# Two-layer transformer encoder with attention and top-2 routed experts

A Trainium2 kernel in raw Bass, and a series of changes to it. Each change is traced through the code, then its result is given.

The kernel runs two layers; in each, attention over 4096 tokens goes in 16 steps of 256 tokens as a software pipeline, in which each compute engine's `body(i, p)` works on neighbouring steps, and routing, expert tiles and a combine follow. TensorE does projections and scores into PSUM banks, ScalarE does evictions and exponentials, VectorE does norms, maxima, masked key copies and low halves, GpSimd does powers and differences, and the sync engine issues DMAs. `Signal` counts a fixed number of increments per step and `wait_step` turns a step into a threshold, while `Chain` numbers single instructions on `pre_dve` and `rr_dve`. Layer 1's `w2` expert weights are staged in `stage` and split into halves by the `between_*` hooks during layer 0's attention, and the last half in `route_dve`. The same `stage` columns later hold `ra`, `rb`, `rsm` and the `yb` buffers, so semaphores must part these uses.

## The inputs

The reference program's inputs, by name, type and shape:

~~~text
x: float32 [64, 64, 128]
ctx_1024: float32 [64, 64, 128]
mask_1x1xSxS2_ik0: int32 [1, 1, 64, 64]
mask_BxSxS2_ik1: int32 [64, 64, 64]
L0_xattn_w_q: float32 [128, 128]
L0_xattn_w_k: float32 [128, 128]
L0_xattn_w_v: float32 [128, 128]
L0_xattn_w_o: float32 [128, 128]
L0_ffn_w_router: float32 [8, 128]
L0_ffn_w1: float32 [128, 2048]
L0_ffn_w2: float32 [2048, 128]
L1_xattn_wq_kernel: float32 [128, 128]
L1_xattn_wq_bias: float32 [128]
L1_xattn_wk_kernel: float32 [128, 128]
L1_xattn_wk_bias: float32 [128]
L1_xattn_wv_kernel: float32 [128, 128]
L1_xattn_wv_bias: float32 [128]
L1_xattn_wo_kernel: float32 [128, 128]
L1_xattn_wo_bias: float32 [128]
L1_ffn_router_w: float32 [8, 128]
L1_ffn_w1: float32 [8, 128, 512]
L1_ffn_w2: float32 [8, 512, 128]
~~~

## The kernel

This version passes the check below. Parts that the changes do not touch are left out, as marked.

~~~python
import numpy as np
import concourse.bass as bass
from concourse import mybir
from contextlib import ExitStack
F32, F16, BF16 = mybir.dt.float32, mybir.dt.float16, mybir.dt.bfloat16
I32, U32 = mybir.dt.int32, mybir.dt.uint32
ALU, ACT, AX = mybir.AluOpType, mybir.ActivationFunctionType, mybir.AxisListType
B, S, D, H = 64, 64, 128, 16
HD = D // H
P = 128
T = B * S
NT = T // P
SB = 4
ST_TOK = SB * S
STEPS = B // SB
PAIRS = SB // 2
G = 4
HPG = H // G
HP = H // 2
STACK = 4
E = 8
FF = (256, 512)
FT = tuple(f // P for f in FF)
SLOT_TILES = 72
FU = 8
ROW = D + 2
CAP = T + P
SPARE_TILE = E * CAP
YROWS = 2 * T
LN_UP = 512.0
W_UP = 2.0 ** 13
DOWN = 2.0 ** -21
MASKED = -(2.0 ** 60)
class Signal:
    def __init__(self, sem, per):
        self.sem, self.per = sem, per
    def after(self, n, k=None):
        return n * self.per + (self.per if k is None else k)
def build(nc, a, out):
    ctx = ExitStack()
    with ctx:
        def sb(name, shape, dt=F32):
            return ctx.enter_context(nc.sbuf_tensor(name, shape, dt))
        def ps(name):
            return ctx.enter_context(nc.psum_tensor(name, [P, 512], F32))
        def sem(name):
            return ctx.enter_context(nc.semaphore(name))
        def signal(name, per=1):
            return Signal(sem(name), per)
        slots_dram = [nc.dram_tensor(f"slots{l}", [SPARE_TILE + P, ROW], F32, kind="Internal").ap() for l in range(2)]
        y_dram = [nc.dram_tensor(f"experts_out{l}", [YROWS, D], F32, kind="Internal").ap() for l in range(2)]
# ... lines 52 to 62 left out
        base8 = cst[:, P + 4 + E + SLOT_TILES + 2:]
        spare = cst[:, P + 4 + E + SLOT_TILES:P + 4 + E + SLOT_TILES + 2]
        cstb = sb("cstb", [P, 5 * P + HP * P], BF16)
        ident_b = cstb[:, 0:P]
# ... lines 67 to 69 left out
        sel_b = cstb[0:3 * H, 5 * P:].rearrange("r (h m) -> r h m", h=HP)
        stage = sb("stage", [P, 4096])
        wq = [[sb(f"wq{l}{s}", [P, D], F16) for s in range(2)] for l in range(2)]
        wk = [[sb(f"wk{l}{s}", [P, D], F16) for s in range(2)] for l in range(2)]
# ... lines 74 to 79 left out
        NCOL = 19
# ... lines 81 to 103 left out
        nat = sb("nat", [P, 2, 2 * ST_TOK], F16)
        kq = [sb(f"kq{p}", [P, G, 2 * ST_TOK], F16) for p in range(2)]
        pick = sb("pick", [P, 4, G, STACK, 32], F16)
        kbd = [sb(f"kbd{p}", [P, G, SB, HPG, S], F16) for p in range(2)]
        cd_hi = sb("cd_hi", [P, SB, 2, S], F16)
        cd_lo = sb("cd_lo", [P, SB, 2, S], F16)
# ... lines 110 to 114 left out
        nmt = sb("nmt", [3 * H, ST_TOK], BF16)
        p_f = sb("p_f", [P, HP, ST_TOK])
        attn_f = kbd[0][:, :, :, :, :].rearrange("p g b h t -> p (g b h t)").bitcast(F32)[:, 0:8 * D].rearrange("p (n d) -> p n d", d=D)
        cst_f = kbd[1][:, :, :, :, :].rearrange("p g b h t -> p (g b h t)").bitcast(F32)[:, 0:(5 + HP) * P]
        p_rows = p_f[0:3, :, :].rearrange("p h t -> p (h t)").rearrange("p (n d) -> p n d", d=D)
        bias_row, brow_t = p_rows[:, 0:4], p_rows[:, 4:8]
        brow_parts = [p_rows[:, 8:12], p_rows[:, 12:16], p_rows[:, 8:12]]
# ... lines 122 to 136 left out
        slot_one = sb("slot_one", [P, PAIRS, 2, E])
        slot_f = sb("slot_f", [P, PAIRS, 2])
        slot_u = [sb(f"slot_u{p}", [P, PAIRS, 2], U32) for p in range(2)]
        ra = stage[:, 0:256].rearrange("p (t e) -> p t e", e=E)
        rb = stage[:, 256:512].rearrange("p (t e) -> p t e", e=E)
        rsm = stage[:, 1280:1280 + 8 * NT].rearrange("p (k t) -> p k t", t=NT)
        gate = sb("gate", [P, 2, NT])
        cnt = sb("cnt", [P, 8, E])
        cnt_i = sb("cnt_i", [P, E], I32)
        tcmp, tadd = (p_f[:, :, :].rearrange("p h t -> p (h t)")[:, c:c + SLOT_TILES * E].rearrange("p (i e) -> p i e", e=E)
                      for c in (0, SLOT_TILES * E))
        texp = sb("texp", [P, SLOT_TILES])
        texp_i = sb("texp_i", [P, SLOT_TILES], I32)
        first = sb("first", [P, SLOT_TILES])
        first_i = sb("first_i", [P, SLOT_TILES], I32)
        run_i = sb("run_i", [P, E], I32)
        xs = [sb(f"xs{p}", [P, ROW]) for p in range(FU)]
        xs_hi = [sb(f"xs_hi{p}", [P, P], F16) for p in range(2)]
        xs_lo = [sb(f"xs_lo{p}", [P, P], F16) for p in range(2)]
        hf = [p_f[:, 2 * p:2 * p + 2, :].rearrange("p h t -> p (h t)") for p in range(2)]
        h_hi = [p_hi[:, 2 * p:2 * p + 2, :].rearrange("p h t -> p (h t)") for p in range(2)]
        h_lo = [p_lo[:, 2 * p:2 * p + 2, :].rearrange("p h t -> p (h t)") for p in range(2)]
        ys = [p_f[:, 4 + p // 2, (p % 2) * D:(p % 2 + 1) * D] for p in range(FU)]
        dst = sb("dst", [P, FU], U32)
        YT, YB = 4, 3
        yb = [stage[:, p * 2 * YT * D:(p + 1) * 2 * YT * D].rearrange("p (t k d) -> p t k d", k=2, d=D) for p in range(YB)]
        fill = sb("fill", [P, ROW])[:, :]
        W01 = ctx.enter_context(nc.psum_tensor("W01", [P, 1024], F32))
        W = [W01[:, 0:512], W01[:, 512:1024], ps("W2"), ps("W3")]
        SC = [ps(f"SC{i}") for i in range(2)]
        SCT = [ps(f"SCT{i}") for i in range(2)]
        ld = {k: sem("ld_" + k) for k in ("ctx", "x", "cst", "attn", "bias", "m0", "m1")}
        N_FFW = 5
        ld_ffw = [sem(f"ld_ffw{i}") for i in range(N_FFW)]
        pre_dve = sem("pre_dve")
        pre_act = sem("pre_act")
# ... lines 173 to 177 left out
        rs1 = signal("rs1")
        xt_mm = signal("xt_mm")
        xt_hi = signal("xt_hi")
        xt_lo = signal("xt_lo")
        kq_mm = signal("kq_mm")
        kq_hi = signal("kq_hi")
        kq_lo = signal("kq_lo")
        sk_mm = signal("sk_mm", G)
        sk_ev = signal("sk_ev", G)
        kb_v = signal("kb_v", 3 * G // 2)
        kb_a = signal("kb_a", G // 2)
        cdup = signal("cdup", 2)
        v_mm = signal("v_mm")
        vh = signal("vh", 2)
        vl = signal("vl", 2)
        s_mm = signal("s_mm", 4)
        mx = signal("mx", 4)
        nms = signal("nms", 4)
        nt_mm = signal("nt_mm")
        nt_ev = signal("nt_ev")
# ... lines 198 to 243 left out
        NCH = NT // YT
        CTX, WQ, WK, WV, WO, WR, W1, W2 = 0, (1, 8), (2, 9), (3, 10), (4, 11), (5, 12), (6, 13), (7, 14)
        BQ, BK, BV, BO = 15, 16, 17, 18
        ESC, KAPV, OSC, RSC, GSC, HS, YSC, BKS, BQS, BOS = range(10)
        class Chain:
            def __init__(self, eng, sm):
                self.eng, self.sem, self.n = eng, sm, 0
            def __call__(self, ins):
                ins.then_inc(self.sem, 1)
                self.n += 1
                return self.n
            def wait(self, n=None):
                self.eng.wait_ge(self.sem, self.n if n is None else n)
        mark = {}
        def wait_step(eng, sig, l, j, k=None):
            if isinstance(j, int):
                j = min(j, STEPS - 1)
                if l * STEPS + j < 0:
                    return
            eng.wait_ge(sig.sem, sig.after(l * STEPS + j, k))
        def apart(eng):
            eng.sem_inc(passed, 1)
        def steps(eng, body, between=None):
            for i in range(6):
                body(i, i % 2)
                if between:
                    between(i)
            with eng.Fori(6, STEPS - 3, 2) as i:
                body(i, 0)
                body(i + 1, 1)
            for i in range(STEPS - 2, STEPS + 5):
                body(i, i % 2)
                if between:
                    between(i)
        def in_range(j):
            return not isinstance(j, int) or 0 <= j < STEPS
# ... lines 280 to 282 left out
        def prologue_sync(sp):
# ... lines 284 to 288 left out
            sp.dma_start(x[:, :, :], a["x"].rearrange("(t p) d -> p t d", p=P)).then_inc(ld["x"], 16)
            sp.dma_start(stage[:, 0:2048], w_dram[0, "w1"]).then_inc(ld_ffw[0], 16)
            sp.dma_start(stage[:, 2048:4096].rearrange("p (k d) -> p k d", d=D), w_dram[0, "w2"]).then_inc(ld_ffw[1], 16)
            sp.wait_ge(pre_pe, NT // 4)
            sp.dma_start(stage2.rearrange("p (e h) -> p e h", e=E), w_dram[1, "w1"]).then_inc(ld_ffw[2], 16)
            sp.wait_ge(pre_dve, mark["ffw_lo", 1])
            sp.dma_start(stage[:, :].rearrange("p (k d) -> p k d", d=D), w_dram[1, "w2"]).then_inc(ld_ffw[3], 16)
            sp.wait_ge(pre_dve, mark["ffw_lo", 2])
            sp.dma_start(mask1, a["mask1"].rearrange("(t p) k -> p t k", p=P)).then_inc(ld["m1"], 16)
            sp.wait_ge(pre_dve, mark["fill"])
            for l in range(2):
                sp.dma_start(slots_dram[l][SPARE_TILE:SPARE_TILE + P, :], fill).then_inc(filled, 16)
        def prologue_act_loads(act):
            act.dma_start(cst[:, :], a["const_f32"]).then_inc(ld["cst"], 16)
# ... lines 303 to 309 left out
        def amax_of(c, col, src):
            return c(nc.vector.tensor_reduce(amax[:, col:col + 1], src, AX.XY if len(src.shape) > 2 else AX.X, ALU.max,
                                             apply_absolute_value=True))
        def scales(c, cols):
            lo, hi = cols
            c(nc.vector.tensor_scalar(pw[:, lo:hi].bitcast(I32), amax[:, lo:hi].bitcast(I32), 0x7F800000, None, ALU.bitwise_and))
            c.wait()
            c(nc.vector.tensor_scalar(pw[:, lo:hi], pw[:, lo:hi], 2.0 ** -6 if lo == CTX else 2.0 ** -14, None, ALU.max))
            c.wait()
            if lo == CTX:
                c(nc.vector.tensor_tensor(pw[:, WQ[1]:WO[1] + 1], pw[:, WQ[1]:WO[1] + 1], pw[:, BQ:BO + 1], ALU.max))
                c.wait()
            c(nc.vector.reciprocal(scl[:, lo:hi], pw[:, lo:hi]))
            c.wait()
            c(nc.vector.tensor_scalar(scl[:, lo:hi], scl[:, lo:hi], W_UP, None, ALU.mult))
            c.wait()
        ATTN_W = [(w, l, n + 4 * l, c) for l in range(2) for n, (w, c) in enumerate(((wq, WQ), (wk, WK), (wv, WV), (wo, WO)))]
        FFW = [(w1, 0, W1, stage[:, 0:2048]), (w2, 0, W2, stage[:, 2048:4096]), (w1, 1, W1, stage2), (w2, 1, W2, stage[:, :])]
        HI_DONE = NT // 4 + 8 + 2 + 1
        def dst_src(w, l, s, n):
            src = attn_f[:, n, :]
            return w[l][s][:, :], src
        def prologue_dve(dve):
# ... lines 333 to 339 left out
            mark["zeroed"] = c.n
            c.wait()
            for p in range(2):
                for h2 in range(2):
# ... lines 344 to 373 left out
            for l in range(2):
                dve.wait_ge(pre_act, NT // 4 + 8 + l + 1)
                c(nc.vector.scalar_tensor_tensor(out=wr[l][1][:, :], in0=rt_f[:, l, :], scalar=scl[:, WR[l]:WR[l] + 1],
                                                 in1=wr[l][0][:, :], op0=ALU.mult, op1=ALU.subtract))
            c.wait()
            eye = ident.rearrange("p (g x) -> p g x", g=G)
            for b_, blocks in enumerate(((0, 1), (2,), (0, 2), (1,))):
                for k in blocks:
                    c(nc.vector.tensor_copy(pick[:, b_, :, k, :], eye))
            for l in range(2):
                def col(k, l=l):
                    return der[:, l, k:k + 1]
                def product(k, xs_, f, l=l):
                    c(nc.vector.tensor_tensor(col(k), xs_[0], xs_[1], ALU.mult))
                    c.wait()
                    for y in xs_[2:]:
                        c(nc.vector.tensor_tensor(col(k), col(k), y, ALU.mult))
                        c.wait()
                    c(nc.vector.tensor_scalar(col(k), col(k), f, None, ALU.mult))
                    c.wait()
                pc = {k: pw[:, v:v + 1] for k, v in (("c", CTX), ("q", WQ[l]), ("k", WK[l]), ("v", WV[l]), ("o", WO[l]), ("r", WR[l]))}
                sc_ = {k: scl[:, v:v + 1] for k, v in (("c", CTX), ("q", WQ[l]), ("k", WK[l]), ("v", WV[l]), ("o", WO[l]))}
# ... lines 396 to 404 left out
            for n, (i, k) in enumerate(((0, BQS), (1, BKS), (3, BOS))):
                dstb, t3 = bias3[:, n, :], brow_t[:, i, :]
                part = brow_parts[0][:, i, :]
                c(nc.vector.tensor_scalar(part, bias_row[:, i, :], der[0:3, 1, k:k + 1], None, ALU.mult))
                c.wait()
                for r in range(3):
                    c(nc.vector.tensor_copy(dstb, part))
                    c.wait()
                    if r == 0:
                        c(nc.vector.tensor_scalar(t3, dstb, ident[0:3, 0:1], None, ALU.mult))
                    else:
                        c(nc.vector.scalar_tensor_tensor(out=t3, in0=dstb, scalar=ident[0:3, r:r + 1], in1=t3,
                                                         op0=ALU.mult, op1=ALU.add))
                    c.wait()
                    if r < 2:
                        nxt = brow_parts[r + 1][:, i, :]
                        c(nc.vector.tensor_tensor(nxt, part, dstb, ALU.subtract))
                        c.wait()
                        part = nxt
                c(nc.vector.tensor_copy(dstb, t3))
            dve.wait_ge(ld["m0"], 32)
            c(nc.vector.tensor_scalar(biasn0[:, :], mask0[:, :], 0.0, MASKED, ALU.is_equal, ALU.mult))
            mark["biasn0"] = c.n
            c.wait()
            mark["attn_ready"] = c.n
            c(nc.vector.memset(fill, 0.0))
            c.wait()
            c(nc.vector.tensor_copy(fill[:, D:ROW], spare))
            mark["fill"] = c.n
            mark["pre_dve"] = c.n
            c.wait()
            return c
        def between_dve(dve, c, i):
            if i == 0:
                for n in range(2):
                    w, l, col, src = FFW[n]
                    dve.wait_ge(ld_ffw[n], 16)
                    amax_of(c, col[l], src)
                mark["ffw_amax", 0] = c.n
            if i in (STEPS - 2, STEPS - 1):
                n = 2 + i - (STEPS - 2)
                w, l, col, src = FFW[n]
                dve.wait_ge(ld_ffw[n], 16)
                amax_of(c, col[l], src)
                mark["ffw_amax", 1] = c.n
            if i in (1, STEPS):
                l = int(i == STEPS)
                dve.wait_ge(pre_pool, 3 + l)
                scales(c, (W1[l], W2[l] + 1))
                mark["ffw_scale", l] = c.n
                p1, p2 = pw[:, W1[l]:W1[l] + 1], pw[:, W2[l]:W2[l] + 1]
                c(nc.vector.tensor_scalar(der[:, l, GSC:GSC + 1], p1, 1.0 / (LN_UP * W_UP), None, ALU.mult))
                c(nc.vector.tensor_scalar(der[:, l, HS:HS + 1], scl[:, W1[l]:W1[l] + 1], 2.0 ** -7, None, ALU.mult))
                c(nc.vector.tensor_tensor(der[:, l, YSC:YSC + 1], p1, p2, ALU.mult))
                c.wait()
                c(nc.vector.tensor_scalar(der[:, l, YSC:YSC + 1], der[:, l, YSC:YSC + 1], 2.0 ** 7 / W_UP ** 2, None, ALU.mult))
            if i in (2, 3, STEPS + 1, STEPS + 5):
                n = {2: 0, 3: 1, STEPS + 1: 2, STEPS + 5: 3}[i]
                w, l, col, src = FFW[n]
                dve.wait_ge(pre_act, HI_DONE + n + 1)
                c(nc.vector.scalar_tensor_tensor(out=w[l][1][:, :], in0=src, scalar=scl[:, col[l]:col[l] + 1],
                                                 in1=w[l][0][:, :], op0=ALU.mult, op1=ALU.subtract))
                mark["ffw_lo", n] = c.n
        def between_pool(pool, i):
            if i in (0, STEPS - 1):
                l = int(i > 0)
                pool.wait_ge(pre_dve, mark["ffw_amax", l])
                cols = slice(W1[l], W2[l] + 1)
                nc.gpsimd.partition_all_reduce(amax[:, cols], amax[:, cols], P, bass.bass_isa.ReduceOp.absmax).then_inc(pre_pool, 1)
        def between_act(act, i):
            n = {2: 0, 3: 1, STEPS + 1: 2, STEPS + 2: 3}.get(i)
            if n is not None:
                w, l, col, src = FFW[n]
                act.wait_ge(pre_dve, mark["ffw_scale", l])
                nc.scalar.activation(w[l][0][:, :], src, ACT.Copy, scale=scl[:, col[l]:col[l] + 1]).then_inc(pre_act, 1)
        def mask1_dve(dve, c):
            dve.wait_ge(ld["m1"], 16)
            c(nc.vector.tensor_scalar(biasn1[:, :, :], mask1.rearrange("p (t k) -> p t k", k=S), 0.0, MASKED, ALU.is_equal, ALU.mult))
            mark["biasn1"] = c.n
# ... lines 484 to 500 left out
        def prologue_act(act):
# ... lines 502 to 513 left out
            mark["pre_act"] = c.n
            c.wait()
        def prologue_pe(pe):
            pe.wait_ge(ld["ctx"], 16)
# ... lines 518 to 528 left out
        def tok(j):
            return j * ST_TOK, j * PAIRS
        LOGITS = slice(ST_TOK, ST_TOK + PAIRS * E)
        RANKS = slice(LOGITS.stop, LOGITS.stop + (PAIRS + 1) * E)
        def attn_pe(pe, l):
            def scores(j, p, u):
                hf_, pair = u // 2, u % 2
                bank = SC[pair]
                if u >= 2:
                    wait_step(pe, mx, l, j, u - 1)
                else:
                    wait_step(pe, mx, l, j - 1, u + 3)
                wait_step(pe, kb_v, l, j, 3 * (hf_ + 1))
                wait_step(pe, kb_a, l, j, hf_ + 1)
                msk = biasn0[:, :] if l == 0 else biasn1[:, j * PAIRS + pair, :]
                nc.tensor.matmul(bank[:, :].rearrange("p (h k) -> p h k", k=S), ident_b,
                                 msk.unsqueeze(1).to_broadcast([P, 8, S]), start=True, stop=True)
                for gl in range(2):
                    g = 2 * hf_ + gl
                    for b2 in range(2):
                        b = 2 * pair + b2
                        last = nc.tensor.matmul(
                            bank[b2 * S:(b2 + 1) * S, gl * 256:(gl + 1) * 256].rearrange("p (h k) -> p h k", k=S),
                            kq[p][:, g, ST_TOK + b * S:ST_TOK + (b + 1) * S],
                            kbd[p][:, g, b], start=False, stop=True, skip_group_check=True)
                last.then_inc(s_mm.sem, 1)
            def transposed_scores(j, p, u):
                bank = SCT[u % 2]
                if u >= 2:
                    wait_step(pe, ex, l, j, 2 * (u - 1))
                else:
                    wait_step(pe, ex, l, j - 1, 2 * (u + 3))
                if u == 0:
                    wait_step(pe, nt_ev, l, j)
                if l == 0:
                    msk = biast0[:, :].unsqueeze(1).to_broadcast([S, 2 * SB, S])
                    o_ = bank[:, :].rearrange("p (r q) -> p r q", q=S)
                else:
                    msk = biast1[:, bass.ds(j * ST_TOK, ST_TOK)].unsqueeze(1).to_broadcast([S, 2, ST_TOK])
                    o_ = bank[:, :].rearrange("p (r q) -> p r q", r=2)
                apart(pe)
                nc.tensor.matmul(o_, dup_b, msk, start=True, stop=True)
                for v in range(2):
                    hp = 2 * u + v
                    g, hh = hp // 2, hp % 2
                    for b in range(SB):
                        nc.tensor.matmul(bank[:, v * ST_TOK + b * S:v * ST_TOK + (b + 1) * S],
                                         kbd[p][:, g, b, 2 * hh:2 * hh + 2].rearrange("p h k -> p (h k)"),
                                         kq[p][:, g, ST_TOK + b * S:ST_TOK + (b + 1) * S], start=False, stop=True,
                                         skip_group_check=True)
                    last = nc.tensor.matmul(bank[:, v * ST_TOK:(v + 1) * ST_TOK], sel_b[:, hp, :], nmt[:, :],
                                            start=False, stop=True, skip_group_check=True)
                last.then_inc(st_mm.sem, 1)
# ... lines 582 to 614 left out
            def stack(j, g):
                if g == 0:
                    wait_step(pe, kq_lo, l, j)
                if g >= 2:
                    wait_step(pe, sk_ev, l, j, g - 1)
                elif g == 1:
                    wait_step(pe, xr, l, j - 3)
                    wait_step(pe, top, l, j - 4)
                    wait_step(pe, ranked, l, j - 5, 2)
                for w in range(2):
                    o_ = W[2 + g % 2][:, w * ST_TOK:(w + 1) * ST_TOK]
                    last = proj(o_, [(pick[:, 2 * w + s_, g].rearrange("p k x -> p (k x)"), nat[:, s_, w * ST_TOK:(w + 1) * ST_TOK])
                                     for s_ in range(2)])
                last.then_inc(sk_mm.sem, 1)
            def body(i, p):
# ... lines 630 to 666 left out
                if in_range(i - 1):
                    transposed_scores(i - 1, q, 2)
                if in_range(i + 1):
                    wait_step(pe, ln1, l, i + 1)
                    wait_step(pe, sk_ev, l, i, 3)
                    transposes(W[2], lambda t: xn[:, t, :], xt_mm)
                if in_range(i):
                    scores(i, p, 0)
                    scores(i, p, 1)
                if in_range(i):
                    wait_step(pe, sk_ev, l, i)
                else:
                    wait_step(pe, xr, l, i - 3)
                    wait_step(pe, top, l, i - 4)
                    wait_step(pe, ranked, l, i - 5, 2)
                if in_range(i - 4):
                    wait_step(pe, hot, l, i - 4)
                    for t, parts in enumerate(([(upper_b, 0)], [(upper_b, 1), (ones_b, 0)], [(ones_b, 0), (ones_b, 1)])):
                        last = proj(W[3][:, RANKS.start + t * E:RANKS.start + (t + 1) * E],
# ... lines 686 to 693 left out
                if in_range(i - 2):
                    wait_step(pe, ot_lo, l, i - 2)
                    for t in range(2):
                        h_, l_ = o_hi[:, t * P:(t + 1) * P], o_lo[:, t * P:(t + 1) * P]
                        last = proj(W[3][:, t * D:(t + 1) * D], [(h_, wo[l][0][:, :]), (h_, wo[l][1][:, :]), (l_, wo[l][0][:, :])])
                        if l == 1:
                            last = nc.tensor.matmul(W[3][:, t * D:(t + 1) * D], ones_b[0:3, :], bias3[:, 2, :], start=False, stop=True,
                                                    skip_group_check=True)
                    last.then_inc(oo_mm.sem, 1)
                if in_range(i - 1):
                    transposed_scores(i - 1, q, 3)
                if in_range(i):
                    scores(i, p, 2)
                    scores(i, p, 3)
                if in_range(i + 1):
                    wait_step(pe, xt_lo, l, i + 1)
                    keys_queries(i + 1)
            wait_step(pe, ln1, l, 0)
            transposes(W[2], lambda t: xn[:, t, :], xt_mm)
            wait_step(pe, xt_lo, l, 0)
            keys_queries(0)
            steps(pe, body)
        def attn_act(act, l):
            def exponentials(j, g):
                wait_step(act, st_mm, l, j, g + 1)
                if g == 0:
                    wait_step(act, pv_mm, l, j - 1)
                wait_step(act, pl, l, j - 1, g + 1)
                src = SCT[g % 2][:, :].rearrange("p (h q) -> p h q", h=2)
                nc.scalar.activation(p_f[:, 2 * g:2 * g + 2, :], src, ACT.Exp, scale=der[:, l, ESC:ESC + 1]).then_inc(ex.sem, 1)
                nc.scalar.activation(p_hi[:, 2 * g:2 * g + 2, :], src, ACT.Exp, scale=der[:, l, ESC:ESC + 1]).then_inc(ex.sem, 1)
            def stack(j, p, g):
                wait_step(act, sk_mm, l, j, g + 1)
                if g == 0:
                    wait_step(act, st_mm, l, j - 2)
                nc.scalar.activation(kq[p][:, g, :], W[2 + g % 2][:, :], ACT.Copy).then_inc(sk_ev.sem, 1)
            def last_head(j, p, g):
                wait_step(act, sk_ev, l, j, g + 2)
                nc.scalar.activation(kbd[p][:, g:g + 2, :, 3, :], kq[p][:, g:g + 2, 0:ST_TOK].rearrange("p g (b k) -> p g b k", k=S), ACT.Copy,
                                     scale=headmask[:, 3:4]).then_inc(kb_a.sem, 1)
            def context_twice(j):
                wait_step(act, v_mm, l, j - 1)
# ... lines 736 to 746 left out
            def body(i, p):
                if in_range(i - 1):
                    wait_step(act, nt_mm, l, i - 1)
                    wait_step(act, st_mm, l, i - 2)
                    nc.scalar.activation(nmt[:, :], W[0][0:3 * H, 0:P].bitcast(BF16), ACT.Copy).then_inc(nt_ev.sem, 1)
                if in_range(i):
                    context_twice(i)
                if in_range(i - 1):
                    exponentials(i - 1, 0)
                if in_range(i):
                    stack(i, p, 0)
                    stack(i, p, 1)
                    last_head(i, p, 0)
                if in_range(i - 2):
                    wait_step(act, ot_mm, l, i - 2)
                    wait_step(act, oo_mm, l, i - 3)
                    nc.scalar.activation(o_hi[:, :], W[0][:, 0:ST_TOK], ACT.Identity, bias=bv_col[:, l:l + 1]).then_inc(ot_hi.sem, 1)
                if in_range(i - 1):
                    exponentials(i - 1, 1)
                if in_range(i - 3):
                    wait_step(act, rt_mm, l, i - 3)
                    wait_step(act, lg_mm, l, i - 4)
                    nc.scalar.activation(r_hi[:, :], W[1][:, 0:ST_TOK], ACT.Copy, scale=LN_UP).then_inc(rt_hi.sem, 1)
                if in_range(i):
                    stack(i, p, 2)
                    stack(i, p, 3)
                    last_head(i, p, 2)
                if in_range(i - 1):
                    exponentials(i - 1, 2)
# ... lines 776 to 792 left out
        def attn_dve(dve, l, pre):
            def stats(sig, which, src, l_, j):
# ... lines 795 to 797 left out
                for t in range(2):
                    dve.wait_ge(sig.sem, sig.after(l * STEPS + j, t + 1))
                    apart(dve)
                    nc.vector.bn_aggr(mv[:, which, t, :], stat[:, which, t, :]).then_inc(sig.sem, 1)
                dve.wait_ge(sig.sem, sig.after(l * STEPS + j, 4))
                nc.vector.tensor_scalar(ve[:, which, :], mv[:, which, :, 1], 1e-5, None, ALU.add).then_inc(sig.sem, 1)
            def norm(sig, rsig, which, src, dst_, l_, j):
                wait_step(dve, rsig, l, j)
                for t in range(2):
                    nc.vector.tensor_scalar(dst_(t), src(t), mv[:, which, t, 0:1], rs[:, which, t:t + 1],
                                            ALU.subtract, ALU.mult).then_inc(sig.sem, 1)
            def ln1_stats(j):
                stats(ln1, 0, lambda t: x[:, j * PAIRS + t, :], l, j)
            def ln1_norm(j):
                wait_step(dve, xt_mm, l, j - 1)
                norm(ln1, rs1, 0, lambda t: x[:, j * PAIRS + t, :], lambda t: xn[:, t, :], l, j)
            def lo_of(out_, in0, s_, in1, sig, op0=ALU.mult):
                nc.vector.scalar_tensor_tensor(out=out_, in0=in0, scalar=s_, in1=in1, op0=op0, op1=ALU.subtract).then_inc(sig.sem, 1)
            def x_halves(j):
                wait_step(dve, xt_hi, l, j)
                lo_of(x_lo[:, :], W[2][:, 0:ST_TOK], LN_UP, x_hi[:, :], xt_lo)
            def largest(j, u):
                wait_step(dve, s_mm, l, j, u + 1)
                nc.vector.tensor_reduce(nmax[:, u % 2, 8 * (u // 2):8 * (u // 2) + 8],
                                        SC[u % 2][:, :].rearrange("p (h k) -> p h k", k=S), AX.X, ALU.max,
                                        negate=True).then_inc(mx.sem, 1)
            def heads_apart(j, p, g):
                wait_step(dve, sk_ev, l, j, g + 2)
                for h in range(3):
                    nc.vector.tensor_scalar(kbd[p][:, g:g + 2, :, h, :], kq[p][:, g:g + 2, 0:ST_TOK].rearrange("p g (b k) -> p g b k", k=S), headmask[:, h:h + 1], None,
                                            ALU.mult).then_inc(kb_v.sem, 1)
            def sums(j):
                wait_step(dve, pv_mm, l, j)
                for b2 in range(2):
                    nc.vector.reciprocal(rden[rows_of[b2], :, :], num[b2][:, :, :, HD]).then_inc(pvn.sem, 1)
            def outputs(j, b2):
                if b2 == 0:
                    wait_step(dve, ot_mm, l, j - 1)
                wait_step(dve, pvn, l, j, b2 + 1)
# ... lines 837 to 844 left out
                lo_of(nat[:, 1, :], W[2][:, :], DOWN, nat[:, 0, :], kq_lo)
            def body(i, p):
                if in_range(i - 3):
                    j = i - 3
                    wait_step(dve, rt_mm, l, j - 1)
                    wait_step(dve, kept, l, j - 1)
                    norm(ln2, rs2, 1, lambda t: x[:, j * PAIRS + t, :], lambda t: xn2[:, t, :], l, j)
                if in_range(i + 1):
                    ln1_stats(i + 1)
                if in_range(i):
                    heads_apart(i, p, 0)
                if in_range(i - 2):
                    wait_step(dve, ot_hi, l, i - 2)
                    lo_of(o_lo[:, :], W[0][:, 0:ST_TOK], bv_col[:, l:l + 1], o_hi[:, :], ot_lo, ALU.add)
                if in_range(i - 4):
                    wait_step(dve, chosen, l, i - 4)
                    wait_step(dve, rank_mm, l, i - 5)
                    nc.vector.tensor_tensor(onehot[:, :, :, :].rearrange("p t k e -> p (t k) e"),
                                            iota8.unsqueeze(1).to_broadcast([P, 2 * PAIRS, E]),
                                            chosen_f[:, :, :].rearrange("p t k -> p (t k)").unsqueeze(2).to_broadcast([P, 2 * PAIRS, E]),
                                            ALU.is_equal).then_inc(hot.sem, 1)
                if in_range(i + 1):
                    ln1_norm(i + 1)
                if in_range(i):
                    heads_apart(i, p, 2)
                    largest(i, 0)
                if in_range(i - 3):
# ... lines 872 to 946 left out
            if l:
                wait_step(dve, ranked, 0, STEPS - 1)
                dve.wait_ge(rr_dve, mark["route_texp", 0])
            nc.vector.tensor_copy(run[:, :], base8).then_inc(run_set, 1)
# ... lines 951 to 958 left out
            keys_queries(0)
            steps(dve, body, (lambda i: between_dve(dve, pre, i)) if l == 0 else None)
        def attn_pool(pool, l):
            def power(which, lsig, rsig, j):
                wait_step(pool, lsig, l, j, 5)
                nc.gpsimd.tensor_tensor(rs[:, which, :], ve[:, which, :], half[:, :], ALU.pow).then_inc(rsig.sem, 1)
            def body(i, p):
# ... lines 966 to 971 left out
                for u in range(4):
                    if in_range(i - 1):
# ... lines 974 to 976 left out
                        wait_step(pool, ex, l, j, 2 * u + 2)
                        nc.gpsimd.tensor_tensor(p_lo[:, 2 * u:2 * u + 2, :], p_f[:, 2 * u:2 * u + 2, :],
                                                p_hi[:, 2 * u:2 * u + 2, :], ALU.subtract).then_inc(pl.sem, 1)
                    if u == 0 and in_range(i - 5):
# ... lines 981 to 1001 left out
                    wait_step(pool, scattered, l, j - 2)
                    apart(pool)
                    nc.gpsimd.tensor_copy(rows[1 - p][:, :, D + 1], chosen_f[:, :, 0]).then_inc(chosen.sem, 1)
                    wait_step(pool, ln2, l, j)
                    apart(pool)
                    nc.gpsimd.tensor_copy(rows[1 - p][:, :, 0:D], xn2[:, :, :]).then_inc(kept.sem, 1)
                    nc.gpsimd.tensor_copy(rows[1 - p][:, :, D], token2[:, bass.ds(j * PAIRS, PAIRS)]).then_inc(kept.sem, 1)
            power(0, ln1, rs1, 0)
            steps(pool, body, (lambda i: between_pool(pool, i)) if l == 0 else None)
        def route_dve(dve, l, c, pre):
            def step(ins):
                c(ins)
                c.wait()
            ve_ = nc.vector
            bc = lambda v: v.to_broadcast([P, NT, E])
            step(ve_.tensor_tensor(cnt[:, 0, :], run[:, :], base8, ALU.subtract))
            step(ve_.tensor_copy(run_i[:, :], run[:, :]))
            mark["route_counts", l] = c.n
            step(ve_.tensor_scalar(cnt_i[:, :], cnt[:, 0, :], P - 1.0, None, ALU.add))
            step(ve_.tensor_scalar(cnt_i[:, :], cnt_i[:, :], 7, None, ALU.arith_shift_right))
            step(ve_.tensor_copy(cnt[:, 1, :], cnt_i[:, :]))
            for r_, s_ in enumerate((1, 2, 4)):
                a_, b_ = cnt[:, 1 + r_, :], cnt[:, 2 + r_, :]
                step(ve_.tensor_copy(b_[:, 0:s_], a_[:, 0:s_]))
                step(ve_.tensor_tensor(b_[:, s_:], a_[:, s_:], a_[:, 0:E - s_], ALU.add))
            incl = cnt[:, 4, :]
            step(ve_.tensor_scalar(cnt[:, 5, :], cnt[:, 1, :], -float(P), float(CAP), ALU.mult, ALU.add))
            step(ve_.tensor_tensor(tcmp, iotat.unsqueeze(2).to_broadcast([P, SLOT_TILES, E]),
                                   incl.unsqueeze(1).to_broadcast([P, SLOT_TILES, E]), ALU.is_ge))
            step(ve_.tensor_reduce(texp[:, :], tcmp[:, :, 0:E - 1], AX.X, ALU.add))
            step(ve_.tensor_copy(texp_i[:, :], texp[:, :]))
            step(ve_.tensor_tensor(tadd, tcmp, cnt[:, 5, :].unsqueeze(1).to_broadcast([P, SLOT_TILES, E]), ALU.mult))
            step(ve_.tensor_reduce(first[:, :], tadd, AX.X, ALU.add))
            step(ve_.scalar_tensor_tensor(out=first[:, :], in0=iotat, scalar=float(P), in1=first[:, :], op0=ALU.mult, op1=ALU.add))
            step(ve_.tensor_scalar(first_i[:, :], first[:, :], float(SPARE_TILE), None, ALU.min))
            mark["route_texp", l] = c.n
            if l == 0:
                between_dve(dve, pre, STEPS + 5)
                pre.wait()
            wait_step(dve, chosen, l, STEPS - 1)
            step(ve_.tensor_tensor(ra, lg8[:, :, :], bc(lg8[:, :, 0:1]), ALU.subtract))
            mark["route_exp", l] = c.n
            dve.wait_ge(rr_act, l + 1)
            step(ve_.tensor_reduce(rsm[:, 0, :], rb, AX.X, ALU.add))
            step(ve_.tensor_tensor(rsm[:, 1, :], rb[:, :, 0], rb[:, :, 1], ALU.add))
            if l == 1:
                step(ve_.scalar_tensor_tensor(out=rsm[:, 1, :], in0=rsm[:, 0, :], scalar=1e-9, in1=rsm[:, 1, :], op0=ALU.mult, op1=ALU.add))
            step(ve_.reciprocal(rsm[:, 2, :], rsm[:, 1, :]))
            for k in range(2):
                step(ve_.tensor_tensor(gate[:, k, :], rb[:, :, k], rsm[:, 2, :], ALU.mult))
            mark["route_gate", l] = c.n
        def route_act(act, l):
            act.wait_ge(rr_dve, mark["route_exp", l])
            nc.scalar.activation(rb, ra, ACT.Exp, scale=der[:, l, RSC:RSC + 1]).then_inc(rr_act, 1)
        LAG_G, LAG_H, LAG_D, LAG_Y = 2, 3, 4, 5
# ... lines 1057 to 1070 left out
        def in_tiles(i):
            return not isinstance(i, int) or 0 <= i < SLOT_TILES
        def wait_sent(eng, l, i, u):
            if l or not isinstance(i, int) or i >= FU:
                eng.wait_ge(y_out[u], (i // FU + l * (SLOT_TILES // FU)) * 16)
        def wait_tile(eng, sig, l, i, k=None):
            eng.wait_ge(sig.sem, sig.after(l * SLOT_TILES + i, k))
        def expert_sync(sp, l, row_regs):
            sp.wait_ge(rr_dve, mark["route_counts", l])
            sp.load(row_regs, run_i[0:1, :])
            for e in range(E):
                row = sp.snap(row_regs[e], min_val=e * CAP, max_val=e * CAP + T)
                sp.dma_start(slots_dram[l][bass.ds(row, P), :], fill).then_inc(spared, 16)
            sp.wait_ge(rr_dve, mark["route_texp", l])
            wait_step(sp, scattered, l, STEPS - 1)
            sp.wait_ge(spared, 16 * E * (l + 1))
            sp.wait_ge(filled, 32)
# ... lines 1088 to 1101 left out
        def wt(eng, sig, l, i, k=None, back=0):
            n = l * (SLOT_TILES + FU) + FU + i - back
            eng.wait_ge(sig.sem, sig.after(n, k))
# ... lines 1105 to 1166 left out
        def expert_dve(dve, l):
            for _ in range(FU):
                dve.sem_inc(fx_lo.sem, 1)
                dve.sem_inc(fh_hi.sem, 1)
                dve.sem_inc(fh_lo.sem, 1)
                dve.sem_inc(fdst.sem, 1)
            def body(i, u):
                p, q = u % 2, 1 - u % 2
                if in_tiles(i - LAG_H):
                    j = i - LAG_H
                    wt(dve, fg, l, j)
                    wt(dve, fd_mm, l, j, back=2)
                    nc.vector.tensor_scalar(h_hi[q][:, 0:FF[l]], hf[q][:, 0:FF[l]], der[:, l, HS:HS + 1], None, ALU.mult).then_inc(fh_hi.sem, 1)
                if in_tiles(i):
                    dve.wait_ge(xs_ld[u], (i // FU + 1 + l * (SLOT_TILES // FU)) * 16)
                    wait_sent(dve, l, i, u)
                    nc.vector.scalar_tensor_tensor(out=dst[:, u:u + 1], in0=xs[u][:, D + 1:D + 2], scalar=texp[:, bass.ds(i, 1)],
                                                   in1=xs[u][:, D:D + 1], op0=ALU.not_equal, op1=ALU.add).then_inc(fdst.sem, 1)
                if in_tiles(i - LAG_H):
                    j = i - LAG_H
                    wt(dve, fh_hi, l, j)
                    nc.vector.scalar_tensor_tensor(out=h_lo[q][:, 0:FF[l]], in0=hf[q][:, 0:FF[l]], scalar=der[:, l, HS:HS + 1],
                                                   in1=h_hi[q][:, 0:FF[l]], op0=ALU.mult, op1=ALU.subtract).then_inc(fh_lo.sem, 1)
                if in_tiles(i):
                    wt(dve, fx_hi, l, i)
                    wt(dve, fu_mm, l, i, back=2)
                    nc.vector.scalar_tensor_tensor(out=xs_lo[p][:, :], in0=W[p][:, 0:P], scalar=LN_UP, in1=xs_hi[p][:, :],
                                                   op0=ALU.mult, op1=ALU.subtract).then_inc(fx_lo.sem, 1)
            tiles(dve, body)
# ... lines 1196 to 1235 left out
        block = ctx.enter_context(nc.Block())
        @block.vector
        def _(dve):
            pre = prologue_dve(dve)
            c = Chain(dve, rr_dve)
            dve.wait_ge(ld["x"], 16)
            for l in range(2):
                attn_dve(dve, l, pre)
                wait_step(dve, ranked, l, STEPS - 1)
                route_dve(dve, l, c, pre)
                if l == 0:
                    mask1_dve(dve, pre)
                expert_dve(dve, l)
                combine_dve(dve, l)
        @block.gpsimd
        def _(pool):
            prologue_pool(pool)
            pool.wait_ge(pre_dve, mark["pre_dve"])
            nc.gpsimd.iota(token2[:, :], pattern=[[2 * P, NT]], base=0, channel_multiplier=2,
# ... lines 1255 to 1293 left out
def constants():
# ... lines 1295 to 1300 left out
    f[:, P + 4 + E:P + 4 + E + SLOT_TILES] = np.arange(SLOT_TILES)
    spare = P + 4 + E + SLOT_TILES
    f[:, spare] = 2 * T
    f[:, spare + 1] = -1
    f[:, spare + 2:] = np.arange(E) * CAP
    b = np.zeros((P, 5 * P + HP * P), np.float32)
    b[:, :P] = np.eye(P)
# ... lines 1308 to 1315 left out
def kernel(**inputs):
# ... lines 1317 to 1332 left out
    for k, v in arrays.items():
        v = np.ascontiguousarray(v)
        feeds[f"in_{k}"] = v
        aps[k] = nc.dram_tensor(f"in_{k}", v.shape, mybir.dt.from_np(v.dtype), kind="ExternalInput").ap()
    out = nc.dram_tensor("out_0", (T, D), F32, kind="ExternalOutput").ap()
# ... lines 1338 to 1341 left out
~~~

## The check

Each version is built for the chip and then run in the instruction-level simulator with its race detector on. The run must end, and the outputs must be finite and agree with the reference within bounds. A version can fail by a data race (a PSUM bank conflict among them), a semaphore race, a deadlock, NaN or inf, wrong values, a read of memory that it has not written, or a refusal by the build. The simulator fills memory that was never written with NaN and refuses most reads of bytes that still belong to an earlier tile.

## Change 1, to the kernel above

~~~diff
--- before.py
+++ after.py
@@ -1037,7 +1037,6 @@
             mark["route_texp", l] = c.n
             if l == 0:
                 between_dve(dve, pre, STEPS + 5)
-                pre.wait()
             wait_step(dve, chosen, l, STEPS - 1)
             step(ve_.tensor_tensor(ra, lg8[:, :, :], bc(lg8[:, :, 0:1]), ALU.subtract))
             mark["route_exp", l] = c.n
~~~

This removes the `pre.wait()` that followed `between_dve(dve, pre, STEPS + 5)` in `route_dve` for layer 0. Two things are to be checked: whether the last `between_dve` read of `stage` is ordered before the `ra` subtraction overwrites columns of `stage`, and whether `route_act`, which waits only on `rr_dve`, writes `rb` after that same read has completed.

In `between_dve` the argument `STEPS + 5` selects `n` = 3, whose `src` is `stage[:, :]`. VectorE's `scalar_tensor_tensor` there reads all 4096 columns and raises only `pre_dve`. The next write is `step(ve_.tensor_tensor(ra, lg8[:, :, :], bc(lg8[:, :, 0:1]), ALU.subtract))`, into columns 0 to 255. Between them stands `wait_step(dve, chosen, l, STEPS - 1)`, a count that the read does not raise, and the `c.wait()` calls inside `step` concern `rr_dve`. No semaphore therefore orders the read before the overwrite, and this is a race on `stage`.

`route_act` waits for `mark["route_exp", l]` on `rr_dve`, the number of the subtraction, and then writes `rb`, columns 256 to 511. The wait puts this write behind `ra`, so `ra` is met first.

The Trainium skill's PSUM page calls VectorE's queue strict FIFO, but that order raises no semaphore, and between two VectorE instructions like these the race detector wants a wait that covers the first or an explicit drain.

Verdict: it fails with a data race.

Result: the version failed with a data race.

~~~text
RaceCondition: Single-core race (core 0)
WRITE(stage) without proper synchronization with prior op READ(stage) which is DVE instruction #929, but this WRITE is only synchronized with DVE instructions through #928.
Prior Instruction I-1577 : DVE TensorScalarPtr wait:S[pre_act]>=23 out=[dt.float16@w211_set:[[4096, 128], [1, 4096]]] in=[dt.float32@stage_set:[[4096, 128], [1, 4096]], dt.float32@scl_set+14:[[19, 128], [1, 1]], dt.float16@w210_set:[[4096, 128], [1, 4096]]] op0=AluOpType.mult reverse0=False op1=AluOpType.subtract reverse1=False apply_transpose=False is_tensor_scalar_addr=False is_scalar_tensor_tensor=True is_tensor_tensor_scan=False negate_second_output=False  update:S[pre_dve]++1
[cut]
~~~

## Change 2, to the kernel above

~~~diff
--- before.py
+++ after.py
@@ -673,6 +673,10 @@
                 if in_range(i):
                     scores(i, p, 0)
                     scores(i, p, 1)
+                if in_range(i - 1):
+                    transposed_scores(i - 1, q, 3)
+                if in_range(i):
+                    scores(i, p, 2)
                 if in_range(i):
                     wait_step(pe, sk_ev, l, i)
                 else:
@@ -700,10 +704,7 @@
                             last = nc.tensor.matmul(W[3][:, t * D:(t + 1) * D], ones_b[0:3, :], bias3[:, 2, :], start=False, stop=True,
                                                     skip_group_check=True)
                     last.then_inc(oo_mm.sem, 1)
-                if in_range(i - 1):
-                    transposed_scores(i - 1, q, 3)
-                if in_range(i):
-                    scores(i, p, 2)
+                if in_range(i):
                     scores(i, p, 3)
                 if in_range(i + 1):
                     wait_step(pe, xt_lo, l, i + 1)
@@ -756,11 +757,12 @@
                 if in_range(i):
                     stack(i, p, 0)
                     stack(i, p, 1)
-                    last_head(i, p, 0)
                 if in_range(i - 2):
                     wait_step(act, ot_mm, l, i - 2)
                     wait_step(act, oo_mm, l, i - 3)
                     nc.scalar.activation(o_hi[:, :], W[0][:, 0:ST_TOK], ACT.Identity, bias=bv_col[:, l:l + 1]).then_inc(ot_hi.sem, 1)
+                if in_range(i):
+                    last_head(i, p, 0)
                 if in_range(i - 1):
                     exponentials(i - 1, 1)
                 if in_range(i - 3):
@@ -851,11 +853,11 @@
                     norm(ln2, rs2, 1, lambda t: x[:, j * PAIRS + t, :], lambda t: xn2[:, t, :], l, j)
                 if in_range(i + 1):
                     ln1_stats(i + 1)
-                if in_range(i):
-                    heads_apart(i, p, 0)
                 if in_range(i - 2):
                     wait_step(dve, ot_hi, l, i - 2)
                     lo_of(o_lo[:, :], W[0][:, 0:ST_TOK], bv_col[:, l:l + 1], o_hi[:, :], ot_lo, ALU.add)
+                if in_range(i):
+                    heads_apart(i, p, 0)
                 if in_range(i - 4):
                     wait_step(dve, chosen, l, i - 4)
                     wait_step(dve, rank_mm, l, i - 5)
@@ -1008,7 +1010,7 @@
                     nc.gpsimd.tensor_copy(rows[1 - p][:, :, D], token2[:, bass.ds(j * PAIRS, PAIRS)]).then_inc(kept.sem, 1)
             power(0, ln1, rs1, 0)
             steps(pool, body, (lambda i: between_pool(pool, i)) if l == 0 else None)
-        def route_dve(dve, l, c, pre):
+        def route_dve(dve, l, c):
             def step(ins):
                 c(ins)
                 c.wait()
@@ -1035,9 +1037,6 @@
             step(ve_.scalar_tensor_tensor(out=first[:, :], in0=iotat, scalar=float(P), in1=first[:, :], op0=ALU.mult, op1=ALU.add))
             step(ve_.tensor_scalar(first_i[:, :], first[:, :], float(SPARE_TILE), None, ALU.min))
             mark["route_texp", l] = c.n
-            if l == 0:
-                between_dve(dve, pre, STEPS + 5)
-                pre.wait()
             wait_step(dve, chosen, l, STEPS - 1)
             step(ve_.tensor_tensor(ra, lg8[:, :, :], bc(lg8[:, :, 0:1]), ALU.subtract))
             mark["route_exp", l] = c.n
@@ -1242,7 +1241,7 @@
             for l in range(2):
                 attn_dve(dve, l, pre)
                 wait_step(dve, ranked, l, STEPS - 1)
-                route_dve(dve, l, c, pre)
+                route_dve(dve, l, c)
                 if l == 0:
                     mask1_dve(dve, pre)
                 expert_dve(dve, l)
~~~

This issues `transposed_scores(i - 1, q, 3)` and `scores(i, p, 2)` earlier, moves `last_head` and `heads_apart` for group 0 later, and drops `between_dve(dve, pre, STEPS + 5)` from `route_dve`. Two things are to be checked: whether the reordered waits on the tensor, scalar and vector engines form no cycle, and whether `w2[1][1]` and `mark["ffw_lo", 3]` are still written somewhere.

On ScalarE the `o_hi` copy, `last_head(i, p, 0)` and `exponentials(i - 1, 1)` are all issued ahead of `stack(i, p, 2)`. TensorE's `wait_step(pe, sk_ev, l, i, 3)` needs that eviction and stands above `scores(i, p, 0)`, so up to step 14 the `ex` count of 4 for `transposed_scores(i - 1, q, 3)` is already met; in steps 15 and 16, which lack that wait, ScalarE's order is the same. `scores(i, p, 2)` needs `largest(i, 0)`, which waits for the earlier `scores(i, p, 0)`, and it needs `kb_v` 6 and `kb_a` 2, which follow `sk_ev` 4. No circle closes there.

`steps` calls `between` for `range(6)` and `range(STEPS - 2, STEPS + 5)`, so up to 20. The branch for `STEPS + 5`, 21, ran only from the deleted call, so `w2[1][1]` and `mark["ffw_lo", 3]` are never written.

That branch also held `dve.wait_ge(pre_act, HI_DONE + n + 1)`, 19 + 3 + 1 = 23. ScalarE's `between_act` at `STEPS + 2` reads `stage[:, :]` and raises only `pre_act`. `route_dve` now reaches `ra`, columns 0 to 255, through `rr_dve` and `chosen` waits alone. The read and the write race in layer 0's routing, before layer 1 can miss its half.

Verdict: it fails with a data race.

Result: the version failed with a data race.

~~~text
RaceCondition: Single-core race (core 0)
WRITE(stage) without proper synchronization with prior op READ(stage) which is Activation instruction #411, but this WRITE is only synchronized with Activation instructions through #410.
Prior Instruction I-5805 : ACT Activation wait:S[pre_dve]>=135 out=[dt.float16@w210_set:[[4096, 128], [1, 4096]]] in=[dt.float32@stage_set:[[4096, 128], [1, 4096]], 0, dt.float32@scl_set+14:[[19, 128], [1, 1]], 0] func=ActivationFunctionType.Copy  update:S[pre_act]++1
Current Instruction I-1577 : DVE TensorTensor wait:S[chosen]>=48 out=[dt.float32@stage_set:[[4096, 128], [1, 256]]] in=[dt.float32@lg8_set:[[256, 128], [1, 256]], dt.float32@lg8_set:[[256, 128], [8, 32], [0, 8]]] op=AluOpType.subtract  update:S[rr_dve]++1
~~~

## Change 3, to the kernel above

~~~diff
--- before.py
+++ after.py
@@ -143,8 +143,7 @@
         gate = sb("gate", [P, 2, NT])
         cnt = sb("cnt", [P, 8, E])
         cnt_i = sb("cnt_i", [P, E], I32)
-        tcmp, tadd = (p_f[:, :, :].rearrange("p h t -> p (h t)")[:, c:c + SLOT_TILES * E].rearrange("p (i e) -> p i e", e=E)
-                      for c in (0, SLOT_TILES * E))
+        tcmp, tadd = (stage[:, c:c + SLOT_TILES * E].rearrange("p (i e) -> p i e", e=E) for c in (2304, 2304 + SLOT_TILES * E))
         texp = sb("texp", [P, SLOT_TILES])
         texp_i = sb("texp_i", [P, SLOT_TILES], I32)
         first = sb("first", [P, SLOT_TILES])
~~~

This moves `tcmp` and `tadd` from `p_f` to columns 2304 to 3455 of `stage`. Two things are to be checked: whether layer 1's `w2` weights in `stage` have had their last read before `route_dve` writes `tcmp` and `tadd` for layer 0, and whether layer 0's use of the overlapping `yb` buffers is finished before `route_dve` writes them for layer 1.

`FFW[3]` is `w2` of layer 1 with source `stage[:, :]`, 4096 columns. ScalarE reads it in `between_act` at `STEPS + 2` and raises `pre_act`. VectorE reads it in `between_dve(dve, pre, STEPS + 5)`, where `dve.wait_ge(pre_act, HI_DONE + n + 1)` waits for 19 + 3 + 1 = 23. In `route_dve` that call comes after `mark["route_texp", l] = c.n`, but `tcmp` (columns 2304 to 2879) and `tadd` (2880 to 3455) are written before that mark.

The waits in `route_dve` ahead of `tcmp` are `step`'s own on `rr_dve`. So the `ALU.is_ge` write is not ordered after ScalarE's read of the same columns: a race on `stage`. A second fault follows on VectorE: its later read for `w2[1][1]` takes comparison results in place of weights. The `tcmp` write precedes that read, so the race is met first.

At the other place, `yb[2]` spans columns 2048 to 3071 and overlaps both tensors, but layer 1's `route_dve` comes only after layer 0's routing has already broken.

Verdict: it fails with a data race.

Result: the version failed with a data race.

~~~text
RaceCondition: Single-core race (core 0)
WRITE(stage) without proper synchronization with prior op READ(stage) which is Activation instruction #411, but this WRITE is only synchronized with Activation instructions through #410.
Prior Instruction I-5808 : ACT Activation wait:S[pre_dve]>=135 out=[dt.float16@w210_set:[[4096, 128], [1, 4096]]] in=[dt.float32@stage_set:[[4096, 128], [1, 4096]], 0, dt.float32@scl_set+14:[[19, 128], [1, 1]], 0] func=ActivationFunctionType.Copy  update:S[pre_act]++1
Current Instruction I-1562 : DVE TensorTensor wait:S[rr_dve]>=12 out=[dt.float32@stage_set+2304:[[4096, 128], [1, 576]]] in=[dt.float32@cst_set+140:[[222, 128], [1, 72], [0, 8]], dt.float32@cnt_set+32:[[64, 128], [0, 72], [1, 8]]] op=AluOpType.is_ge  update:S[rr_dve]++1
~~~

## Change 4, to the kernel above

~~~diff
--- before.py
+++ after.py
@@ -673,6 +673,10 @@
                 if in_range(i):
                     scores(i, p, 0)
                     scores(i, p, 1)
+                if in_range(i - 1):
+                    transposed_scores(i - 1, q, 3)
+                if in_range(i):
+                    scores(i, p, 2)
                 if in_range(i):
                     wait_step(pe, sk_ev, l, i)
                 else:
@@ -700,10 +704,7 @@
                             last = nc.tensor.matmul(W[3][:, t * D:(t + 1) * D], ones_b[0:3, :], bias3[:, 2, :], start=False, stop=True,
                                                     skip_group_check=True)
                     last.then_inc(oo_mm.sem, 1)
-                if in_range(i - 1):
-                    transposed_scores(i - 1, q, 3)
-                if in_range(i):
-                    scores(i, p, 2)
+                if in_range(i):
                     scores(i, p, 3)
                 if in_range(i + 1):
                     wait_step(pe, xt_lo, l, i + 1)
@@ -756,11 +757,12 @@
                 if in_range(i):
                     stack(i, p, 0)
                     stack(i, p, 1)
-                    last_head(i, p, 0)
                 if in_range(i - 2):
                     wait_step(act, ot_mm, l, i - 2)
                     wait_step(act, oo_mm, l, i - 3)
                     nc.scalar.activation(o_hi[:, :], W[0][:, 0:ST_TOK], ACT.Identity, bias=bv_col[:, l:l + 1]).then_inc(ot_hi.sem, 1)
+                if in_range(i):
+                    last_head(i, p, 0)
                 if in_range(i - 1):
                     exponentials(i - 1, 1)
                 if in_range(i - 3):
@@ -822,9 +824,9 @@
                                         SC[u % 2][:, :].rearrange("p (h k) -> p h k", k=S), AX.X, ALU.max,
                                         negate=True).then_inc(mx.sem, 1)
             def heads_apart(j, p, g):
-                wait_step(dve, sk_ev, l, j, g + 2)
+                wait_step(dve, sk_ev, l, j, g + 1)
                 for h in range(3):
-                    nc.vector.tensor_scalar(kbd[p][:, g:g + 2, :, h, :], kq[p][:, g:g + 2, 0:ST_TOK].rearrange("p g (b k) -> p g b k", k=S), headmask[:, h:h + 1], None,
+                    nc.vector.tensor_scalar(kbd[p][:, g, :, h, :], kq[p][:, g, 0:ST_TOK].rearrange("p (b k) -> p b k", k=S), headmask[:, h:h + 1], None,
                                             ALU.mult).then_inc(kb_v.sem, 1)
             def sums(j):
                 wait_step(dve, pv_mm, l, j)
@@ -853,9 +855,12 @@
                     ln1_stats(i + 1)
                 if in_range(i):
                     heads_apart(i, p, 0)
+                    heads_apart(i, p, 1)
                 if in_range(i - 2):
                     wait_step(dve, ot_hi, l, i - 2)
                     lo_of(o_lo[:, :], W[0][:, 0:ST_TOK], bv_col[:, l:l + 1], o_hi[:, :], ot_lo, ALU.add)
+                if in_range(i):
+                    heads_apart(i, p, 0)
                 if in_range(i - 4):
                     wait_step(dve, chosen, l, i - 4)
                     wait_step(dve, rank_mm, l, i - 5)
~~~

This makes `heads_apart` handle one group per call, calls it for groups 0, 1, 0 and 2 in each step, and reorders score matmuls and `last_head`. Two things are to be checked: whether heads 0 to 2 of every group of `kbd` are written before they are read, and whether the `kb_v` increments per step match the `3 * G // 2` its waits assume.

One VectorE step now calls `heads_apart` for groups 0, 1, 0 and 2, and each call writes heads 0 to 2 of a single group. The repeated call for group 0 waits for `sk_ev` 1, a count raised by ScalarE's `stack`, and for nothing that `heads_apart` raises. At step 0 `in_range(i - 2)` is false, so not even `ot_hi` stands between. Its first instruction rewrites `kbd[0][:, 0, :, 0, :]` with no semaphore covering the first write: a write-after-write race. Both writes carry the same product of `kq` and `headmask`, so a chip would not be harmed by this one.

Group 3 gets no call at all, a second fault. `scores(i, p, 0)` stands behind `wait_step(pe, ln1, l, i + 1)`, whose last counts come from `ln1_norm(i + 1)`, issued after the repeated call. The rewrite is therefore met before TensorE reads `kbd` in step 0.

Four calls give 12 increments of `kb_v` per step against `3 * G // 2` = 6. Step 1's threshold 6 + 3 = 9 is then met by step 0 alone, also later.

Verdict: it fails with a data race.

Result: the version failed with a data race.

~~~text
RaceCondition: Single-core race (core 0)
WRITE(kbd0) without proper synchronization with prior op WRITE(kbd0) which is DVE instruction #133, but this WRITE is only synchronized with DVE instructions through #131.
Prior Instruction I-288 : DVE TensorScalarPtr wait:S[sk_ev]>=1 out=[dt.float16@kbd0_set:[[4096, 128], [256, 4], [1, 64]]] in=[dt.float16@kq0_set:[[2048, 128], [1, 256]], dt.float32@cst_set+128:[[222, 128], [1, 1]]] op0=AluOpType.mult reverse0=False op1=AluOpType.bypass reverse1=False apply_transpose=False is_tensor_scalar_addr=False is_scalar_tensor_tensor=False is_tensor_tensor_scan=False negate_second_output=False  update:S[kb_v]++1
[cut]
~~~

## Change 5, to the kernel above

~~~diff
--- before.py
+++ after.py
@@ -822,9 +822,9 @@
                                         SC[u % 2][:, :].rearrange("p (h k) -> p h k", k=S), AX.X, ALU.max,
                                         negate=True).then_inc(mx.sem, 1)
             def heads_apart(j, p, g):
-                wait_step(dve, sk_ev, l, j, g + 2)
+                wait_step(dve, sk_ev, l, j, g + 1)
                 for h in range(3):
-                    nc.vector.tensor_scalar(kbd[p][:, g:g + 2, :, h, :], kq[p][:, g:g + 2, 0:ST_TOK].rearrange("p g (b k) -> p g b k", k=S), headmask[:, h:h + 1], None,
+                    nc.vector.tensor_scalar(kbd[p][:, g, :, h, :], kq[p][:, g, 0:ST_TOK].rearrange("p (b k) -> p b k", k=S), headmask[:, h:h + 1], None,
                                             ALU.mult).then_inc(kb_v.sem, 1)
             def sums(j):
                 wait_step(dve, pv_mm, l, j)
@@ -853,6 +853,7 @@
                     ln1_stats(i + 1)
                 if in_range(i):
                     heads_apart(i, p, 0)
+                    heads_apart(i, p, 1)
                 if in_range(i - 2):
                     wait_step(dve, ot_hi, l, i - 2)
                     lo_of(o_lo[:, :], W[0][:, 0:ST_TOK], bv_col[:, l:l + 1], o_hi[:, :], ot_lo, ALU.add)
~~~

This makes `heads_apart` handle one group per call, waiting for `sk_ev` of that group, and adds a call for group 1. Two things are to be checked: whether the calls in one step write heads 0 to 2 of all `G` groups of `kbd`, and whether their `kb_v` increments add up to the `3 * G // 2` per step on which the waits in `scores` rely.

The calls in one step are `heads_apart(i, p, 0)`, `heads_apart(i, p, 1)` and, further down, `heads_apart(i, p, 2)`. Each writes `kbd[p][:, g, :, h, :]` for heads 0 to 2 of one group, so groups 0, 1 and 2 are covered and group 3 is not. ScalarE's `last_head(i, p, 2)` writes only head 3 of groups 2 and 3. The alias `attn_f` takes the first `8 * D` = 1024 float32 values, 2048 of 4096 float16 columns, which are groups 0 and 1. Heads 0 to 2 of group 3, within columns 3072 to 4095, stay unwritten in `kbd[0]`.

Three calls raise `kb_v` 9 times per step against `3 * G // 2` = 6. In step 0 `scores(0, p, 2)` waits for 6, which groups 0 and 1 already supply, and for `mx` 1 and `kb_a` 2, which also arrive. Its loop over `gl` then reads `kbd[p][:, g, b]` with `g` = 3 and meets memory that was not written. The surplus also satisfies step 1's threshold of 6 + 3 = 9 inside step 0, but that is later.

Verdict: it reads memory that it has not written, or goes out of bounds.

Result: the version read memory that it had not written, or went out of bounds.

~~~text
RuntimeError: Attempt to read data for sbuf tensor kbd0 (id: 70) accessed memory that's partially uninitialized
~~~

## Change 6, to the kernel above

~~~diff
--- before.py
+++ after.py
@@ -458,13 +458,20 @@
                 c(nc.vector.tensor_tensor(der[:, l, YSC:YSC + 1], p1, p2, ALU.mult))
                 c.wait()
                 c(nc.vector.tensor_scalar(der[:, l, YSC:YSC + 1], der[:, l, YSC:YSC + 1], 2.0 ** 7 / W_UP ** 2, None, ALU.mult))
-            if i in (2, 3, STEPS + 1, STEPS + 5):
-                n = {2: 0, 3: 1, STEPS + 1: 2, STEPS + 5: 3}[i]
+            if i in (2, 3, STEPS + 1, STEPS + 2):
+                n = {2: 0, 3: 1, STEPS + 1: 2, STEPS + 2: 3}[i]
                 w, l, col, src = FFW[n]
                 dve.wait_ge(pre_act, HI_DONE + n + 1)
                 c(nc.vector.scalar_tensor_tensor(out=w[l][1][:, :], in0=src, scalar=scl[:, col[l]:col[l] + 1],
                                                  in1=w[l][0][:, :], op0=ALU.mult, op1=ALU.subtract))
                 mark["ffw_lo", n] = c.n
+            if i == STEPS + 2:
+                c.wait()
+                c(nc.vector.memset(fill, 0.0))
+                c.wait()
+                c(nc.vector.tensor_copy(fill[:, D:ROW], spare))
+                mark["fill"] = c.n
+                c.wait()
         def between_pool(pool, i):
             if i in (0, STEPS - 1):
                 l = int(i > 0)
@@ -673,6 +680,10 @@
                 if in_range(i):
                     scores(i, p, 0)
                     scores(i, p, 1)
+                if in_range(i - 1):
+                    transposed_scores(i - 1, q, 3)
+                if in_range(i):
+                    scores(i, p, 2)
                 if in_range(i):
                     wait_step(pe, sk_ev, l, i)
                 else:
@@ -700,10 +711,7 @@
                             last = nc.tensor.matmul(W[3][:, t * D:(t + 1) * D], ones_b[0:3, :], bias3[:, 2, :], start=False, stop=True,
                                                     skip_group_check=True)
                     last.then_inc(oo_mm.sem, 1)
-                if in_range(i - 1):
-                    transposed_scores(i - 1, q, 3)
-                if in_range(i):
-                    scores(i, p, 2)
+                if in_range(i):
                     scores(i, p, 3)
                 if in_range(i + 1):
                     wait_step(pe, xt_lo, l, i + 1)
@@ -756,11 +764,12 @@
                 if in_range(i):
                     stack(i, p, 0)
                     stack(i, p, 1)
-                    last_head(i, p, 0)
                 if in_range(i - 2):
                     wait_step(act, ot_mm, l, i - 2)
                     wait_step(act, oo_mm, l, i - 3)
                     nc.scalar.activation(o_hi[:, :], W[0][:, 0:ST_TOK], ACT.Identity, bias=bv_col[:, l:l + 1]).then_inc(ot_hi.sem, 1)
+                if in_range(i):
+                    last_head(i, p, 0)
                 if in_range(i - 1):
                     exponentials(i - 1, 1)
                 if in_range(i - 3):
@@ -851,11 +860,11 @@
                     norm(ln2, rs2, 1, lambda t: x[:, j * PAIRS + t, :], lambda t: xn2[:, t, :], l, j)
                 if in_range(i + 1):
                     ln1_stats(i + 1)
-                if in_range(i):
-                    heads_apart(i, p, 0)
                 if in_range(i - 2):
                     wait_step(dve, ot_hi, l, i - 2)
                     lo_of(o_lo[:, :], W[0][:, 0:ST_TOK], bv_col[:, l:l + 1], o_hi[:, :], ot_lo, ALU.add)
+                if in_range(i):
+                    heads_apart(i, p, 0)
                 if in_range(i - 4):
                     wait_step(dve, chosen, l, i - 4)
                     wait_step(dve, rank_mm, l, i - 5)
~~~

This computes the last `ffw_lo` half at `STEPS + 2`, refills `fill` there with a new `mark["fill"]`, and reorders score matmuls, `last_head` and `heads_apart`. Two things are to be checked: whether the reordered waits, with the earlier wait on `pre_act`, form no cycle, and whether every read of `fill` is ordered after the rewrite through the `mark["fill"]` that `prologue_sync` sees.

ScalarE issues the `o_hi` copy, `last_head(i, p, 0)` and `exponentials(i - 1, 1)` ahead of `stack(i, p, 2)`. Up to step 14 TensorE's `wait_step(pe, sk_ev, l, i, 3)`, above `scores(i, p, 0)`, so already implies `kb_a` 1 and `ex` 4; `wait_step(pe, ln1, l, i + 1)` puts VectorE past `heads_apart(i, p, 0)`. In the kernel above, which passes, the first of these waits already depends on the `o_hi` copy, so the body issues `ot_mm` above it, also in steps 15 and 16, where both waits are absent. `scores(i, p, 2)` needs `largest(i, 0)`, fed by the earlier `scores(i, p, 0)`, and `kb_v` 6 and `kb_a` 2, which follow `sk_ev` 4, a count for which the kernel above waits right after `scores(i, p, 1)`. After its body 18 VectorE waits for `pre_act` 19 + 3 + 1 = 23. ScalarE's activation follows `r_hi` of step 15, whose `xn2` `norm` writes first in VectorE's body 18, and `ffw_scale` dates from hook 16. No circle closes.

`prologue_sync` looks up `mark["ffw_lo", 2]`, set while VectorE's stream is traced, so it sees the later `mark["fill"]`, and its two DMAs wait for it. `expert_sync` reads `fill` after `mark["route_counts", l]`, raised once VectorE has passed the rewrite's final `c.wait()`. No printed DMA reads `fill` sooner. The first `c.wait()` of the new block also completes the `stage` read before `ra`.

Verdict: it passes the check.

Result: the version passed the check.

## Change 7, to the kernel above

~~~diff
--- before.py
+++ after.py
@@ -160,7 +160,7 @@
         dst = sb("dst", [P, FU], U32)
         YT, YB = 4, 3
         yb = [stage[:, p * 2 * YT * D:(p + 1) * 2 * YT * D].rearrange("p (t k d) -> p t k d", k=2, d=D) for p in range(YB)]
-        fill = sb("fill", [P, ROW])[:, :]
+        fill = stage[:, 4096 - ROW:]
         W01 = ctx.enter_context(nc.psum_tensor("W01", [P, 1024], F32))
         W = [W01[:, 0:512], W01[:, 512:1024], ps("W2"), ps("W3")]
         SC = [ps(f"SC{i}") for i in range(2)]
@@ -184,8 +184,8 @@
         kq_lo = signal("kq_lo")
         sk_mm = signal("sk_mm", G)
         sk_ev = signal("sk_ev", G)
-        kb_v = signal("kb_v", 3 * G // 2)
-        kb_a = signal("kb_a", G // 2)
+        kb_v = signal("kb_v", 3 * G)
+        kb_a = signal("kb_a", G)
         cdup = signal("cdup", 2)
         v_mm = signal("v_mm")
         vh = signal("vh", 2)
~~~

This places `fill` in the last `ROW` columns of `stage` and doubles the per-step counts of `kb_v` and `kb_a`. Two things are to be checked: whether `fill` still holds its zeros and `spare` values whenever a DMA reads it, given the weight loads into `stage`, and whether `heads_apart` and `last_head` increment `kb_v` and `kb_a` by `3 * G` and `G` per step.

`fill` now occupies columns 3966 to 4095 of `stage`, since `ROW` = 130. `prologue_sync` loads layer 0's `w2` into `stage[:, 2048:4096]`, raising `ld_ffw[1]` by 16. The Trainium skill's DMA page lets only the full 16 mean that the data has landed. VectorE issues `c(nc.vector.memset(fill, 0.0))` in `prologue_dve` behind a wait on its own `pre_dve`. It waits for `ld_ffw[1]` only in `between_dve` at `i` = 0, after the prologue. The DMA write and the memset of the same columns are unordered: a race on `stage`. Either the weights lose their last columns or `fill` loses its zeros.

`heads_apart` is called twice per step with three increments, 6 of `kb_v`; `last_head` gives 2 of `kb_a`. The signals now assume 12 and 4. At step 1 `scores(1, p, 0)` waits for 12 + 3 = 15, while both steps give 12. VectorE stops at `largest(1, 0)`, which waits for those scores, so step 2's increments never come. That deadlock lies in attention, after the prologue's race.

Verdict: it fails with a data race.

Result: the version failed with a data race.

~~~text
RaceCondition: Single-core race (core 0)
WRITE(stage) without proper synchronization with prior op WRITE(stage) that updates ld_ffw1 to 16, but this WRITE only waited on ld_ffw1 >= 0.
Prior Instruction I-14250 :  SP DMACopy out=[dt.float32@stage_set+2048:[[4096, 128], [128, 16], [1, 128]]] in=[dt.float32@in_L0_ffn_w2_set:[[512, 32], [16384, 16], [1, 512]]] queue=qSPDynamicHW mode=Copy oob_is_err=True cce_op=AluOpType.bypass single_packet=False dst_dge_shape=(262144, 4, 512, 16, 1048576, 32, 0, 1) ant_dge_precooked=False  update:S[ld_ffw1]+=16
Current Instruction I-251 : DVE Memset wait:S[pre_dve]>=115 out=[dt.float32@stage_set+3966:[[4096, 128], [1, 130]]] mode=Const constant=0  update:S[pre_dve]++1
~~~
